# A change to a kernel

A Trainium2 kernel in Tile for eight cores. Each change is traced through the code before it is run; then its result is given, and at the end why.

## The inputs

From the reference program:

~~~python
kernel_name = 'mk_seq_preln_d2_jaxref_r8_9adbea'
~~~

The reference program's inputs, by name, type and shape, before any split over the cores:

~~~text
L0_attn_x: bfloat16 [8, 256, 128]
L0_attn_w_qkv: bfloat16 [384, 128]
L0_attn_w_out: bfloat16 [128, 128]
L0_ffn_w_gate_w: bfloat16 [128, 8]
L0_ffn_w_gate_b: bfloat16 [8]
L0_ffn_W1: bfloat16 [8, 128, 32]
L0_ffn_b1: bfloat16 [8, 32]
L0_ffn_W2: bfloat16 [8, 32, 128]
L0_ffn_b2: bfloat16 [8, 128]
L1_attn_w_kv_down: bfloat16 [128, 128]
L1_attn_w_kv_up: bfloat16 [128, 2048]
L1_attn_w_q: bfloat16 [128, 1024]
L1_attn_w_out: bfloat16 [1024, 128]
L1_ffn_w_in: bfloat16 [512, 128]
L1_ffn_w_out: bfloat16 [128, 256]
L1_ffn_w1: bfloat16 [512, 128]
L1_ffn_w2: bfloat16 [8, 128, 256]
L1_ffn_wg: bfloat16 [2, 128]
L1_ffn_we: bfloat16 [8, 128]
L1_ffn_gb: bfloat16 [2]
L1_ffn_eb: bfloat16 [8]
~~~

## The kernel

This version passes the check below.

~~~python
import ml_dtypes
import numpy as np
import concourse.bass as bass
import concourse.tile as tile
from concourse import bass_isa, mybir
F32 = mybir.dt.float32
BF16 = mybir.dt.bfloat16
I32 = mybir.dt.int32
ALU = mybir.AluOpType
ACT = mybir.ActivationFunctionType
AX = mybir.AxisListType
GROUPS = [list(range(8))]
NEG = -30000.0
def input_shard_spec():
    return {"L0_attn_x": (("core_a", "core_b", "hbm"), None, None)}
def _consts():
    p = np.arange(128)
    ident = np.eye(128)
    keep = (p[:, None] <= p[None, :]).astype(np.float64)
    neg = np.where(p[:, None] <= p[None, :], 0.0, -1e30)
    s = np.arange(256)
    w = np.where(s[:, None] > s[None, :], 1.0, 0.0) + np.where(s[:, None] == s[None, :], -512.0, 0.0)
    w0, w1 = w[0::2], w[1::2]
    bd = np.zeros((128, 16, 9))
    for h in range(16):
        bd[h * 8 : h * 8 + 8, h, :] = 1.0
    jm = np.zeros((128, 4))
    jm[p, (p // 8) % 4] = 1.0
    sel = np.zeros((128, 16))
    sel[p[:48], p[:48] % 16] = 1.0
    negkq = np.where(p[:, None] <= p[None, :], 0.0, NEG)
    parts = [ident, np.eye(128) - 1.0 / 128, jm, bd.reshape(128, 144), keep, neg, w0, w1, negkq, sel]
    names = ["ident", "cen", "jm", "bd", "keep", "neg", "w0", "w1", "negkq", "sel"]
    offs, o = {}, 0
    for n, a in zip(names, parts):
        offs[n] = (o, a.shape[1])
        o += a.shape[1]
    return np.concatenate(parts, 1).astype(ml_dtypes.bfloat16), offs
def bc(ap, axis, n):
    a = ap.unsqueeze(axis)
    shape = list(a.shape)
    shape[axis] = n
    return a.broadcast_to(shape)
def kernel(tc: tile.TileContext, ins: dict, outs: list) -> None:
    nc = tc.nc
    out = outs[0]
    cdata, offs = _consts()
    V, S, P, T = nc.vector, nc.scalar, nc.gpsimd, nc.tensor
    with (
        tc.sbuf_pool(name="cst", bufs=1) as cst,
        tc.sbuf_pool(name="act", bufs=1) as sb,
        tc.sbuf_pool(name="work", bufs=2) as wk,
        tc.psum_pool(name="ps", bufs=5) as psp,
        tc.psum_pool(name="px", bufs=1) as pxp,
        tc.psum_pool(name="pt", bufs=2) as ptp,
    ):
        def ps(shape, name, dtype=F32):
            return psp.tile(shape, dtype, name=name, tag="ps")
        def psx(shape, name, dtype=F32):
            return pxp.tile(shape, dtype, name=name, tag="px")
        def pst(shape, name, dtype=F32):
            return ptp.tile(shape, dtype, name=name, tag="pt")
        def mm(o, l, r, start=True, stop=True):
            return T.matmul(o, l, r, start=start, stop=stop, skip_group_check=True)
        def load(eng, name, shape, src):
            t = cst.tile(shape, BF16, name=name)
            eng.dma_start(out=t[:], in_=src)
            return t
        wz = cst.tile([128, 256], BF16, name="wz")
        V.memset(wz[:], 1.0)
        wps = []
        def warm(n):
            for _ in range(n):
                mm(wps[-1][:], wz[:, 0:128], wz[:])
        blk = lambda a: a.rearrange("(i p) d -> p i d", p=128)
        xb = load(nc.sync, "xb", [128, 2, 128], ins["L0_attn_x"][0, :, :].rearrange("(p i) d -> p i d", i=2))
        cc_dram = nc.inline_tensor(cdata, name="kconsts")
        cb = cst.tile([128, cdata.shape[1]], BF16, name="cb")
        c1 = offs["keep"][0]
        nc.scalar.dma_start(out=cb[:, 0:c1], in_=cc_dram[:, 0:c1])
        wqkv = load(nc.sync, "wqkv", [128, 3, 128], blk(ins["L0_attn_w_qkv"][:, :]))
        nc.scalar.dma_start(out=cb[:, c1:], in_=cc_dram[:, c1:])
        wo0 = load(nc.sync, "wo0", [128, 128], ins["L0_attn_w_out"][:, :])
        wdn = load(nc.sync, "wdn", [128, 128], ins["L1_attn_w_kv_down"][:, :])
        wq = load(nc.sync, "wq", [128, 1024], ins["L1_attn_w_q"][:, :])
        wup = load(nc.sync, "wup", [128, 2048], ins["L1_attn_w_kv_up"][:, :])
        wg0 = load(nc.gpsimd, "wg0", [128, 8], ins["L0_ffn_w_gate_w"][:, :])
        gb0 = load(nc.gpsimd, "gb0", [128, 8], ins["L0_ffn_w_gate_b"][:].unsqueeze(0).broadcast_to([128, 8]))
        w1e = load(nc.gpsimd, "w1e", [128, 8, 32], ins["L0_ffn_W1"][:, :, :].rearrange("e d h -> d e h"))
        w2e = load(nc.gpsimd, "w2e", [128, 2, 128], blk(ins["L0_ffn_W2"][:, :, :].flatten_outer_dims()))
        b1b = load(nc.gpsimd, "b1b", [128, 2], ins["L0_ffn_b1"][:, :].flatten().rearrange("(j p) -> p j", p=128))
        b2e = load(nc.gpsimd, "b2e", [8, 128], ins["L0_ffn_b2"][:, :])
        wo1 = load(nc.sync, "wo1", [128, 8, 128], blk(ins["L1_attn_w_out"][:, :]))
        win = cst.tile([128, 8, 128], BF16, name="win")
        nc.sync.dma_start(out=win[:, 0:4], in_=blk(ins["L1_ffn_w_in"][:, :]))
        nc.sync.dma_start(out=win[:, 4:8], in_=blk(ins["L1_ffn_w1"][:, :]))
        wof = load(nc.sync, "wof", [128, 256], ins["L1_ffn_w_out"][:, :])
        w2f = load(nc.sync, "w2f", [128, 8, 256], ins["L1_ffn_w2"][:, :, :].rearrange("e d h -> d e h"))
        wge = cst.tile([10, 128], BF16, name="wge")
        nc.gpsimd.dma_start(out=wge[0:2], in_=ins["L1_ffn_wg"][:, :])
        nc.gpsimd.dma_start(out=wge[2:10], in_=ins["L1_ffn_we"][:, :])
        b10 = cst.tile([128, 10], BF16, name="b10")
        nc.gpsimd.dma_start(out=b10[:, 0:2], in_=ins["L1_ffn_gb"][:].unsqueeze(0).broadcast_to([128, 2]))
        nc.gpsimd.dma_start(out=b10[:, 2:10], in_=ins["L1_ffn_eb"][:].unsqueeze(0).broadcast_to([128, 8]))
        def c(name):
            o, n = offs[name]
            return cb[:, o : o + n]
        ident = c("ident")
        RSQRT, EXP = "abs_reciprocal_sqrt_and_small", "exp_and_others"
        S.preload_act_table_set(RSQRT)
        eps = cst.tile([128, 1], F32, name="eps")
        V.memset(eps[:], 1e-5)
        ENG = {mybir.EngineType.PE, mybir.EngineType.DVE, mybir.EngineType.Activation, mybir.EngineType.Pool}
        ones = cst.tile([128, 1], BF16, name="ones")
        V.memset(ones[:], 1.0)
        ones32 = cst.tile([128, 1], F32, name="ones32")
        V.memset(ones32[:], 1.0)
        ident32 = cst.tile([128, 128], F32, name="ident32")
        jm = cst.tile([128, 4], F32, name="jm")
        def transposes(dst, srcs, eng, nrow=128):
            n = len(srcs)
            pt = pst([128, 8, 128], "ptr", BF16)
            for i, s_ in enumerate(srcs):
                T.transpose(pt[:, i, 0:nrow], s_, ident[0:nrow, 0:nrow])
            if eng is S:
                S.copy(dst, pt[:, 0:n, 0:nrow])
            else:
                eng.tensor_copy(dst, pt[:, 0:n, 0:nrow])
        def ln_tiles(nm):
            return [sb.tile([128, 2, k], F32, name=n + nm) for n, k in (("st", 6), ("mv", 2), ("rs", 1))]
        def ln_stats(xf, tiles):
            st, mv, rs = tiles
            for i in (0, 1):
                V.bn_stats(st[:, i, :], xf[i])
            for i in range(2):
                V.bn_aggr(mv[:, i, :], st[:, i, :])
            S.activation(rs[:], mv[:, :, 1:2], ACT.Abs_reciprocal_sqrt, bias=eps[:])
        def residual(x, xp, tiles):
            st, mv, rs = tiles
            for i in range(2):
                V.bn_stats(st[:, i, :], xp[i][:])
                S.copy(x[:, 1 - i, :], xp[1 - i][:])
            for i in range(2):
                V.bn_aggr(mv[:, i, :], st[:, i, :])
            S.activation(rs[:], mv[:, :, 1:2], ACT.Abs_reciprocal_sqrt, bias=eps[:])
        def ln_xn(xf, tiles):
            st, mv, rs = tiles
            xn = wk.tile([128, 2, 128], BF16, name="xn")
            for i in range(2):
                V.tensor_scalar(xn[:, i, :], xf[:, i, :], mv[:, i, 0:1], rs[:, i], ALU.subtract, ALU.mult)
            return xn
        def ln_T(xn, nm, split=True):
            xnT = sb.tile([128, 256], BF16, name="xnT_" + nm)
            xnTv = xnT[:].rearrange("d (p i) -> d i p", i=2)
            pts = [ps([128, 128], "ptx", BF16) for i in range(2)]
            for i in range(2):
                T.transpose(pts[i][:], xn[:, i, :], ident)
            for i in range(2):
                if i == 1 and split:
                    S.copy(xnTv[:, i, :], pts[i][:])
                else:
                    V.tensor_copy(xnTv[:, i, :], pts[i][:])
            return xnT
        def raw_logits(xf, x32, lp, w32, W):
            xp = ps([128, 2, 128], "xTp")
            for i in range(2):
                T.transpose(xp[:, i, :], xf[:, i, :], ident32[:])
            S.copy(x32[:], xp[:])
            warm(W)
            for i in range(2):
                mm(lp[:, i, :], x32[:, i, :], w32, i == 0)
        P.tensor_copy(ident32[:], ident)
        b1f = cst.tile([128, 2], F32, name="b1f")
        va = sb.tile([128, 2, 16, 65], BF16, name="va")
        P.memset(va[:, :, :, 64:65], 1.0)
        v1 = sb.tile([128, 2, 16, 9], BF16, name="v1")
        P.memset(v1[:, :, :, 8:9], 1.0)
        wqkvT = cst.tile([128, 3, 128], BF16, name="wqkvT")
        wdo = cst.tile([128, 2, 128], BF16, name="wdo")
        wdT, wo0T = wdo[:, 0], wdo[:, 1]
        wqT = cst.tile([128, 8, 128], BF16, name="wqT")
        wdkT = cst.tile([128, 8, 128], BF16, name="wdkT")
        am = cst.tile([128, 8, 2, 128], BF16, name="am")
        winT = cst.tile([128, 8, 128], BF16, name="winT")
        wofT = cst.tile([128, 2, 128], BF16, name="wofT")
        w2T = cst.tile([128, 2, 8, 128], BF16, name="w2T")
        wgeT = cst.tile([128, 10], BF16, name="wgeT")
        wgec = cst.tile([128, 10], F32, name="wgec")
        wp_w2 = []
        x2h = sb.tile([128, 2, 2, 128], BF16, name="x2h")
        def split_hi_lo(h, x):
            P.tensor_copy(h[:, 0], x[:])
            P.tensor_tensor(h[:, 1], x[:], h[:, 0], ALU.subtract)
        wdv = cst.tile([128, 2, 512], BF16, name="wdv")
        wgc = cst.tile([128, 8], F32, name="wgc")
        with tc.manual_schedule(engines=ENG):
            V.tensor_copy(jm[:], c("jm"))
            wps.append(psx([128, 256], "warm"))
            warm(13)
            wq_pt = pst([128, 3, 128], "ptr3", BF16)
            for i in range(3):
                T.transpose(wq_pt[:, i, :], wqkv[:, i, :], ident)
            warm(3)
            lna = ln_tiles("a0")
            ln_stats([xb[:, 0, :], xb[:, 1, :]], lna)
            S.preload_act_table_set(EXP)
            V.tensor_copy(wqkvT[:], wq_pt[:, 0:3, :])
            xn = ln_xn(xb, lna)
            xnT = ln_T(xn, "a0")
            warm(3)
            qk_ps = ps([128, 2, 256], "qkps")
            for j in (1, 0):
                mm(qk_ps[:, j, :], wqkvT[:, j, :], xnT[:])
            kv_ps = ps([128, 2, 2, 128], "kvps")
            for i in range(2):
                mm(kv_ps[:, i], xnT[:, i * 128 : i * 128 + 128], wqkvT[:, 1:3, :])
            phiT = sb.tile([128, 2, 256], BF16, name="phiT")
            qx = sb.tile([128, 4, 256], BF16, name="qx")
            eqk = sb.tile([128, 2, 256], BF16, name="eqk")
            rq = sb.tile([128, 256], F32, name="rq")
            phik = sb.tile([128, 128], BF16, name="phik")
            ekk = sb.tile([128, 128], BF16, name="ekk")
            S.activation(eqk[:, 1, :], qk_ps[:, 1, :], ACT.Exp)
            S.activation(rq[:], qk_ps[:, 0, :], ACT.Relu, scale=-1.0)
            S.activation(eqk[:, 0, :], rq[:], ACT.Exp, scale=-1.0)
            S.activation(rq[:, 0:128], kv_ps[:, 0, 0, :], ACT.Relu, scale=-1.0)
            S.activation(ekk[:], rq[:, 0:128], ACT.Exp, scale=-1.0)
            S.preload_act_table_set(RSQRT)
            V.tensor_scalar(eqk[:, 1, :], eqk[:, 1, :], 1.0, None, ALU.min)
            for j in (1, 0):
                V.scalar_tensor_tensor(phiT[:, j, :], qk_ps[:, j, :], 0.0, eqk[:, j, :], ALU.max, ALU.add)
            pt_wd = pst([128, 2, 128], "ptw", BF16)
            T.transpose(pt_wd[:, 0, :], wdn[:], ident)
            T.transpose(pt_wd[:, 1, :], wo0[:], ident)
            pt_wq = pst([128, 8, 128], "ptq", BF16)
            for j in range(8):
                T.transpose(pt_wq[:, j, :], wq[:, 128 * j : 128 * j + 128], ident)
            for j in range(4):
                if j == 3:
                    S.activation(qx[:, j, :], phiT[:, 0, :], ACT.Copy, scale=jm[:, j : j + 1])
                else:
                    V.tensor_scalar(qx[:, j, :], phiT[:, 0, :], jm[:, j : j + 1], None, ALU.mult)
            S.copy(v1[:, :, :, 0:8], kv_ps[:, :, 1, :].rearrange("p i (h e) -> p i h e", e=8))
            S.copy(wdo[:], pt_wd[:])
            V.scalar_tensor_tensor(phik[:], kv_ps[:, 0, 0, :], 0.0, ekk[:], ALU.max, ALU.add)
            at0 = sb.tile([128, 2, 16, 128], BF16, name="at0")
            keep = c("keep")
            def wdk(j):
                wp = pst([128, 4, 128], "wdkps")
                for u in range(4):
                    mm(wp[:, u, :], wup[:, 128 * (4 * j + u) : 128 * (4 * j + u) + 128], wdT)
                return wp
            def score(i, g):
                sp = ps([128, 4, 128], "scps")
                r = slice(32 * g, 32 * g + 32)
                mm(sp[:], phiT[r, 1, i * 128 : i * 128 + 128], qx[r, :, i * 128 : i * 128 + 128])
                return sp
            def masked(i, g, sp, how):
                dst = at0[:, i, 4 * g : 4 * g + 4, :]
                if how == "V":
                    V.tensor_tensor(dst, sp[:], bc(keep, 1, 4), ALU.mult)
                elif how == "M":
                    mm(sp[:], ident, bc(c("neg"), 1, 4), False, True)
                    S.activation(dst, sp[:], ACT.Relu)
                else:
                    S.copy(dst, sp[:])
                    P.affine_select(dst, dst, pattern=[[0, 4], [1, 128]], compare_op=ALU.is_ge, fill=0.0, base=0, channel_multiplier=-1)
            warm(5)
            u0 = [score(0, g) for g in range(4)]
            u11, u13 = score(1, 1), score(1, 3)
            masked(0, 0, u0[0], "V")
            masked(0, 1, u0[1], "P")
            masked(0, 2, u0[2], "V")
            masked(0, 3, u0[3], "P")
            V.tensor_copy(wqT[:], pt_wq[:])
            wpk = [wdk(0)]
            u10, u12 = score(1, 0), score(1, 2)
            masked(1, 1, u11, "P")
            masked(1, 3, u13, "P")
            masked(1, 0, u10, "V")
            masked(1, 2, u12, "V")
            P.tensor_copy(b1f[:], b1b[:])
            wpk.append(wdk(1))
            for j in range(2):
                S.copy(wdkT[:, 4 * j : 4 * j + 4, :], wpk[j][:])
            warm(4)
            s_ps = ps([128, 144], "sps")
            mm(s_ps[:], phik[:], v1[:, 0].rearrange("p h e -> p (h e)"))
            sbd = sb.tile([128, 144], BF16, name="sbd")
            V.tensor_tensor(sbd[:], s_ps[:], c("bd"), ALU.mult)
            oT = sb.tile([128, 256], BF16, name="oT")
            den = sb.tile([128, 2, 16], F32, name="den")
            o0 = sb.tile([128, 2, 16, 8], BF16, name="o0")
            def numer(i):
                nps = ps([128, 16, 9], "nps")
                for k, g in enumerate((0, 1, 2, 3) if i == 0 else (1, 3, 0, 2)):
                    for h in range(4 * g, 4 * g + 4):
                        mm(nps[:, h, :], at0[:, i, h, :], v1[:, i, h, :], k == 0 and h == 4 * g, i == 0)
                if i == 1:
                    mm(nps[:].rearrange("p h e -> p (h e)"), phiT[:, 0, 128:256], sbd[:], False, True)
                return nps
            def norm(i, nps):
                V.tensor_scalar(den[:, i], nps[:, :, 8], 1e-6, None, ALU.max)
                V.reciprocal(den[:, i], den[:, i])
                V.tensor_tensor(o0[:, i], nps[:, :, 0:8], bc(den[:, i], 2, 8), ALU.mult)
                pt = ps([128, 128], "pto", BF16)
                T.transpose(pt[:], o0[:, i].rearrange("p h e -> p (h e)"), ident)
                return pt
            def amul(par, j, eng):
                wp = pst([128, 4, 128], "amps")
                b = 64 * par
                for u in range(4):
                    mm(wp[:, u, :], wqT[b : b + 64, 4 * j + u, :], wdkT[b : b + 64, 4 * j + u, :])
                dst = am[:, 4 * j : 4 * j + 4, par, :]
                if eng is S:
                    S.activation(dst, wp[:], ACT.Copy, scale=0.125)
                else:
                    V.tensor_scalar(dst, wp[:], 0.125, None, ALU.mult)
            def dvmul(j, eng):
                wp = pst([128, 512], "wdvps")
                mm(wp[:], wdT, wup[:, 1024 + 512 * j : 1536 + 512 * j])
                if eng is S:
                    S.copy(wdv[:, j, :], wp[:])
                else:
                    V.tensor_copy(wdv[:, j, :], wp[:])
            n0 = numer(0)
            amul(0, 0, S)
            amul(1, 0, S)
            n1 = numer(1)
            gp = ps([128, 8], "gp")
            mm(gp[:], c("cen"), wg0[:])
            S.copy(wgc[:], gp[:])
            warm(3)
            pt0 = norm(0, n0)
            amul(0, 1, S)
            amul(1, 1, S)
            warm(3)
            pt1 = norm(1, n1)
            V.tensor_copy(oT[:, 0:128], pt0[:])
            V.tensor_copy(oT[:, 128:256], pt1[:])
            x1p = [ps([128, 128], "op0") for i in range(2)]
            for i in range(2):
                mm(x1p[i][:], ident, xb[:, i, :], True, False)
            warm(3)
            for i in range(2):
                mm(x1p[i][:], oT[:, i::2], wo0T, False, True)
            wp_win = pst([128, 8, 128], "ptwin", BF16)
            for j in range(8):
                T.transpose(wp_win[:, j, :], win[:, j, :], ident)
            x1 = sb.tile([128, 2, 128], F32, name="x1")
            lnb = ln_tiles("f0")
            residual(x1, x1p, lnb)
            S.preload_act_table_set("gelu_and_others")
            x32 = sb.tile([128, 2, 128], F32, name="x32_f0")
            lp = ps([128, 2, 8], "lgp")
            warm(2)
            xTp = ps([128, 2, 128], "xTp")
            for i in range(2):
                T.transpose(xTp[:, i, :], x1[:, i, :], ident32[:])
            S.copy(x32[:], xTp[:])
            x2p = [ps([128, 128], "f0ps") for i in range(2)]
            for i in range(2):
                mm(x2p[i][:], ident32[:], x1[:, i, :], True, False)
            V.tensor_copy(winT[:], wp_win[:])
            xn = ln_xn(x1, lnb)
            for i in range(2):
                mm(lp[:, i, :], x32[:, i, :], wgc[:], i == 0)
            rs = lnb[2]
            lg = sb.tile([128, 2, 8], F32, name="lg")
            top = sb.tile([128, 2, 8], F32, name="top")
            un = sb.tile([128, 2, 8], BF16, name="un")
            for i in range(2):
                V.scalar_tensor_tensor(lg[:, i, :], lp[:, i, :], rs[:, i], gb0[:], ALU.mult, ALU.add)
            lga = sb.tile([128, 9, 16], F32, name="lga")
            with tc.collective(replica_groups=GROUPS, shared_outs=[lga[:, 0:8, :]], sems=1) as cc:
                (recv,) = cc.sems
                inc = cc.remote_dma_broadcast_einops(lga[:, 0:8, :], lg[:].rearrange("p a b -> p (a b)"), remote_sem=recv, repeat="R p f -> S p R f")
                cc.wait_inc(recv, inc, acquire=[lga[:, 0:8, :]])
            xnT = ln_T(xn, "f0", False)
            for i in range(2):
                V.max(top[:, i, :], lg[:, i, :])
                V.tensor_scalar(un[:, i, :], lg[:, i, :], top[:, i, 1:2], None, ALU.is_lt)
            warm(2)
            h_ps = ps([128, 2, 256], "hps")
            hg = sb.tile([128, 2, 256], BF16, name="hg")
            for j in range(2):
                mm(h_ps[:, j, :], w1e[:, 4 * j : 4 * j + 4, :].rearrange("p e h -> p (e h)"), xnT[:])
            unx = sb.tile([128, 2, 8, 32], BF16, name="unx")
            hm = sb.tile([128, 2, 256], BF16, name="hm")
            sel8 = sb.tile([8, 256], BF16, name="sel8")
            flag = sb.tile([1, 1], F32, name="flag")
            few = sb.tile([1, 8], F32, name="few")
            x2 = sb.tile([128, 2, 128], F32, name="x2")
            lnc = ln_tiles("a1")
            vv = ps([128, 2, 256], "vv")
            v8 = ps([8, 256], "v8")
            def selection():
                for i in range(2):
                    for j in range(2):
                        mm(vv[:, j, :], unx[:, i, 4 * j : 4 * j + 4, :].rearrange("p e h -> p (e h)"), c("w%d" % i), j == 0 and i == 0, i == 1)
                for i in range(2):
                    mm(v8[:], un[:, i, :], c("w%d" % i), i == 0, i == 1)
            S.copy(unx[:, 0], bc(un[:, 0], 2, 32))
            for j in range(2):
                S.activation(hg[:, j, :], h_ps[:, j, :], ACT.Gelu, bias=b1f[:, j : j + 1])
            cnt_ps = pst([1, 8], "cntps")
            for i in range(2):
                mm(cnt_ps[:], ones[:], un[:, i, :], i == 0, i == 1)
            V.tensor_copy(unx[:, 1], bc(un[:, 1], 2, 32))
            V.tensor_scalar(few[:], cnt_ps[:], 128.0, None, ALU.is_lt, ALU.add, accum_out=flag[:])
            selection()
            rv = nc.values_load(flag[0:1, 0:1].bitcast(I32), min_val=0, max_val=2**30)
            with tc.If(rv > 0):
                S.preload_act_table_set(EXP)
                V.tensor_copy(lga[:, 8, :], lg[:].rearrange("p i e -> p (i e)"))
                la = lga[:].rearrange("p r (i e) -> p (r i) e", e=8)
                tpa = sb.tile([128, 18, 8], F32, name="tpa")
                gz = sb.tile([128, 18, 8], F32, name="gz")
                gs = sb.tile([128, 18], F32, name="gs")
                gm = sb.tile([128, 18, 8], F32, name="gm")
                for k in range(18):
                    V.max(tpa[:, k, :], la[:, k, :])
                V.tensor_tensor(gz[:], la, tpa[:, :, 0:1].broadcast_to([128, 18, 8]), ALU.subtract)
                S.activation(gz[:], gz[:], ACT.Exp)
                V.tensor_tensor(gm[:], la, tpa[:, :, 1:2].broadcast_to([128, 18, 8]), ALU.is_ge)
                V.tensor_reduce(gs[:], gz[:], AX.X, ALU.add)
                V.reciprocal(gs[:], gs[:])
                V.tensor_tensor(gm[:], gm[:], gz[:], ALU.mult)
                V.tensor_tensor(gm[:], gm[:], bc(gs[:], 2, 8), ALU.mult)
                dsum = sb.tile([128, 16], F32, name="dsum")
                V.tensor_reduce(dsum[:], gm[:, 0:16, :].rearrange("p (r i) e -> p (i e) r", i=2), AX.X, ALU.add)
                V.tensor_scalar(dsum[:], dsum[:], 1e-6, None, ALU.add)
                V.reciprocal(dsum[:], dsum[:])
                route = sb.tile([128, 16], F32, name="route")
                V.scalar_tensor_tensor(route[:], gm[:, 16:18, :].rearrange("p i e -> p (i e)"), 8.0, dsum[:], ALU.mult, ALU.mult)
                parts = sb.tile([128, 3, 16], BF16, name="parts")
                rest = sb.tile([128, 2, 16], F32, name="rest")
                V.tensor_copy(parts[:, 0, :], route[:])
                V.tensor_tensor(rest[:, 0, :], route[:], parts[:, 0, :], ALU.subtract)
                V.tensor_copy(parts[:, 1, :], rest[:, 0, :])
                V.tensor_tensor(rest[:, 1, :], rest[:, 0, :], parts[:, 1, :], ALU.subtract)
                V.tensor_copy(parts[:, 2, :], rest[:, 1, :])
                rt_ps = pst([48, 128], "rtps", BF16)
                T.transpose(rt_ps[:], parts[:].rearrange("p k c -> p (k c)"), ident)
                rT = sb.tile([48, 128], BF16, name="rT")
                V.tensor_copy(rT[:], rt_ps[:])
                junk = [sb.tile([128, 256], BF16, name="junk%d" % k) for k in range(2)]
                rank = [sb.tile([128, 2, 4], F32, name="rank%d" % k) for k in range(2)]
                for k in range(4):
                    rb = pst([128, 2, 256], "rb")
                    es_ = (2 * (k // 2) + 4 * (k % 2), 2 * (k // 2) + 4 * (k % 2) + 1)
                    for q, e_ in enumerate(es_):
                        for i in range(2):
                            hot = c("sel")[0:48, 8 * i + e_ : 8 * i + e_ + 1].broadcast_to([48, 128])
                            mm(rb[:, q, 128 * i : 128 * i + 128], hot, rT[:], q == 0 and i == 0, True)
                    for q, e_ in enumerate(es_):
                        for i in range(2):
                            r1 = route[:, 8 * i + e_ : 8 * i + e_ + 1]
                            acc = rank[k % 2][:, i, e_ % 4 : e_ % 4 + 1]
                            if k % 2 == 0:
                                V.tensor_scalar(junk[0][:], rb[:, q, :], r1, None, ALU.is_gt, ALU.add, accum_out=acc)
                            else:
                                S.activation(junk[1][:], rb[:, q, :], ACT.Sign, bias=r1, scale=-1.0, accum_out=acc)
                V.scalar_tensor_tensor(un[:, :, 0:4], rank[0][:], 127.5, un[:, :, 0:4], ALU.is_gt, ALU.max)
                V.scalar_tensor_tensor(un[:, :, 4:8], rank[1][:], -0.5, un[:, :, 4:8], ALU.is_lt, ALU.max)
                V.tensor_copy(unx[:], bc(un[:], 3, 32))
                selection()
            S.preload_act_table_set(RSQRT)
            for j in range(2):
                V.scalar_tensor_tensor(hm[:, j, :], vv[:, j, :], -384.0, hg[:, j, :], ALU.is_ge, ALU.mult)
            V.tensor_scalar(sel8[:], v8[:], -384.0, None, ALU.is_ge)
            warm(3)
            for j in range(2):
                for i in range(2):
                    mm(x2p[i][:], hm[:, j, i::2], w2e[:, j, :], False, False)
            for i in range(2):
                mm(x2p[i][:], sel8[:, i::2], b2e[:], False, True)
            wp_w2.append(pst([128, 8, 128], "ptw2", BF16))
            for e_ in range(8):
                T.transpose(wp_w2[0][:, e_, :], w2f[:, e_, 0:128], ident)
            residual(x2, x2p, lnc)
            dvmul(0, S)
            warm(4)
            xn = ln_xn(x2, lnc)
            xnT = ln_T(xn, "a1")
            V.tensor_copy(w2T[:, 0], wp_w2[0][:])
            S.preload_act_table_set(EXP)
            dvmul(1, S)
            split_hi_lo(x2h, x2)
        def ffn_weights(k):
            if k == 0:
                transposes(wgeT[:].unsqueeze(1), [wge[:]], V, nrow=10)
                gp = pst([128, 10], "gp1")
                mm(gp[:], c("cen"), wgeT[:])
                V.tensor_copy(wgec[:], gp[:])
            elif k == 1:
                transposes(w2T[:, 1], [w2f[:, e_, 128:256] for e_ in range(8)], V)
            elif k == 2:
                transposes(wofT[:], [wof[:, 128 * j : 128 * j + 128] for j in range(2)], V)
        gT = sb.tile([128, 16, 256], BF16, name="gT")
        e0 = sb.tile([128, 16, 256], BF16, name="e0")
        e1 = sb.tile([128, 16, 128], BF16, name="e1")
        gmm = []
        def gproj(h2, eng):
            gp_ = ps([128, 2, 256], "gps")
            for u in range(2):
                last = mm(gp_[:, u, :], am[:, h2, u, :], xnT[:])
            gmm.append(last.ins)
            if eng is S:
                S.copy(gT[:, 2 * h2 : 2 * h2 + 2, :], gp_[:])
            else:
                V.tensor_copy(gT[:, 2 * h2 : 2 * h2 + 2, :], gp_[:])
        def causal(a):
            P.affine_select(a, a, pattern=[[0, a.shape[1]], [1, 128]], compare_op=ALU.is_ge, fill=0.0, base=0, channel_multiplier=-1)
        def sc0(h2):
            p0 = ps([128, 2, 256], "t0")
            mm(p0[:], xnT[:, 0:128], gT[:, 2 * h2 : 2 * h2 + 2, :])
            S.activation(e0[:, 2 * h2 : 2 * h2 + 2, :], p0[:], ACT.Exp)
            causal(e0[:, 2 * h2 : 2 * h2 + 2, 0:128])
        def sc1(h4):
            p1 = psx([128, 4, 128], "t1")
            mm(p1[:], xnT[:, 128:256], gT[:, 4 * h4 : 4 * h4 + 4, 128:256])
            S.activation(e1[:, 4 * h4 : 4 * h4 + 4, :], p1[:], ACT.Exp)
            causal(e1[:, 4 * h4 : 4 * h4 + 4, :])
        def vproj(i, u):
            pv = ps([128, 8, 64], "pv")
            mm(pv[:].rearrange("p h d -> p (h d)"), xnT[:, 128 * i : 128 * i + 128], wdv[:, u, :])
            S.copy(va[:, i, 8 * u : 8 * u + 8, 0:64], pv[:])
        yb = sb.tile([128, 2, 16, 64], BF16, name="yb")
        yT = sb.tile([128, 8, 256], BF16, name="yT")
        rden = sb.tile([128, 2, 16], F32, name="rden")
        def pv_(i, h4, alloc=ps):
            yp = alloc([128, 4, 65], "yp")
            for u in range(4):
                h = 4 * h4 + u
                mm(yp[:, u, :], e0[:, h, 128 * i : 128 * i + 128], va[:, 0, h, :], u == 0, i == 0)
                if i == 1:
                    mm(yp[:, u, :], e1[:, h, :], va[:, 1, h, :], False, True)
            V.reciprocal(rden[:, i, 4 * h4 : 4 * h4 + 4], yp[:, :, 64])
            V.tensor_tensor(yb[:, i, 4 * h4 : 4 * h4 + 4, :], yp[:, :, 0:64], bc(rden[:, i, 4 * h4 : 4 * h4 + 4], 2, 64), ALU.mult)
        def ytrans(i, w, eng):
            pt = pst([128, 4, 128], "pty", BF16)
            for j in range(4):
                T.transpose(pt[:, j, :], yb[:, i, 8 * w + 2 * j : 8 * w + 2 * j + 2, :].rearrange("p h d -> p (h d)"), ident)
            dst = yT[:, 4 * w : 4 * w + 4, 128 * i : 128 * i + 128]
            if eng is None:
                last_pt.append(pt)
            elif eng is S:
                S.copy(dst, pt[:])
            else:
                V.tensor_copy(dst, pt[:])
        x3p = [None, None]
        last_pt = []
        def ident_x2(first):
            for i in range(2):
                if first:
                    x3p[i] = ps([128, 128], "op1")
                for k in range(2):
                    mm(x3p[i][:], ident, x2h[:, k, i, :], k == 0, False)
        def outproj1():
            for j in range(4):
                for i in range(2):
                    mm(x3p[i][:], yT[:, j, i::2], wo1[:, j, :], False, False)
        gproj(0, V)
        gproj(1, S)
        vproj(0, 0)
        for h4 in range(4):
            sc0(2 * h4)
            if h4 < 3:
                gproj(2 * h4 + 2, V)
                gproj(2 * h4 + 3, V)
            sc0(2 * h4 + 1)
            sc1(h4)
            with tc.issue_after(gmm[min(2 * h4 + 2, 7)]):
                ffn_weights(h4)
            if h4 == 0:
                vproj(1, 0)
            if h4 == 1:
                vproj(0, 1)
                vproj(1, 1)
            if h4:
                pv_(0, h4 - 1)
                pv_(1, h4 - 1)
            if h4 == 2:
                ytrans(0, 0, S)
                ytrans(1, 0, S)
        with tc.manual_schedule(engines=ENG - {mybir.EngineType.Pool}):
            pv_(0, 3)
            S.preload_act_table_set(RSQRT)
            wps.append(psx([128, 256], "warm2"))
            ident_x2(True)
            pv_(1, 3)
            outproj1()
            ytrans(0, 1, S)
            okd = sb.tile([128, 2, 16], F32, name="okd")
            oks = sb.tile([128, 1], F32, name="oks")
            flag2 = sb.tile([1, 1], I32, name="flag2")
            V.tensor_scalar(okd[:], rden[:], 1e20, None, ALU.is_lt)
            V.scalar_tensor_tensor(okd[:], rden[:], 1e-30, okd[:], ALU.is_gt, ALU.mult, accum_out=oks[:])
            warm(2)
            ok_ps = psx([1, 1], "okps")
            ytrans(1, 1, None)
            mm(ok_ps[:], oks[:], ones32[:])
            V.tensor_copy(yT[:, 4:8, 128:256], last_pt[0][:])
            V.tensor_scalar(flag2[:], ok_ps[:], 4095.5, None, ALU.is_lt)
        wps.append(psx([128, 256], "warm3"))
        x3 = sb.tile([128, 2, 128], F32, name="x3")
        x32f = sb.tile([128, 2, 128], F32, name="x32_f1")
        lp = ps([128, 2, 10], "lgp")
        lnf = ln_tiles("f1")
        def outproj2():
            for j in range(4, 8):
                for i in range(2):
                    mm(x3p[i][:], yT[:, j, i::2], wo1[:, j, :], False, j == 7)
        with tc.manual_schedule(engines=ENG):
            outproj2()
            rv2 = nc.values_load(flag2[0:1, 0:1], min_val=0, max_val=1)
            with tc.If(rv2 > 0):
                S.preload_act_table_set(EXP)
                s0 = sb.tile([128, 16, 256], F32, name="s0")
                s1 = sb.tile([128, 16, 128], F32, name="s1")
                m0 = sb.tile([128, 16, 256], F32, name="m0")
                m1 = sb.tile([128, 16, 128], F32, name="m1")
                for h2 in range(8):
                    p0 = ps([128, 2, 256], "r0")
                    mm(p0[:], xnT[:, 0:128], gT[:, 2 * h2 : 2 * h2 + 2, :], True, False)
                    mm(p0[:, :, 0:128], ident, bc(c("negkq"), 1, 2), False, True)
                    S.copy(s0[:, 2 * h2 : 2 * h2 + 2, :], p0[:])
                for h4 in range(4):
                    p1 = ps([128, 4, 128], "r1")
                    mm(p1[:], xnT[:, 128:256], gT[:, 4 * h4 : 4 * h4 + 4, 128:256], True, False)
                    mm(p1[:], ident, bc(c("negkq"), 1, 4), False, True)
                    V.tensor_copy(s1[:, 4 * h4 : 4 * h4 + 4, :], p1[:])
                flat = lambda t: t[:].rearrange("p a b -> p (a b)")
                P.partition_all_reduce(flat(m0), flat(s0), 128, bass_isa.ReduceOp.max)
                P.partition_all_reduce(flat(m1), flat(s1), 128, bass_isa.ReduceOp.max)
                V.tensor_tensor(m0[:, :, 128:256], m0[:, :, 128:256], m1[:], ALU.max)
                V.tensor_tensor(s0[:], s0[:], m0[:], ALU.subtract)
                V.tensor_tensor(s1[:], s1[:], m0[:, :, 128:256], ALU.subtract)
                S.activation(e0[:], s0[:], ACT.Exp)
                S.activation(e1[:], s1[:], ACT.Exp)
                for i in range(2):
                    for h4 in range(4):
                        pv_(i, h4, ps)
                    for w in range(2):
                        ytrans(i, w, V)
                ident_x2(False)
                outproj1()
                outproj2()
                S.preload_act_table_set(RSQRT)
            warm(3)
            residual(x3, x3p, lnf)
            S.preload_act_table_set("silu_and_others")
            xTp = ps([128, 2, 128], "xTp")
            for i in range(2):
                T.transpose(xTp[:, i, :], x3[:, i, :], ident32[:])
            warm(4)
            S.copy(x32f[:], xTp[:])
            x3h = sb.tile([128, 2, 2, 128], BF16, name="x3h")
            split_hi_lo(x3h, x3)
            xn = ln_xn(x3, lnf)
            xnT = ln_T(xn, "f1")
            for i in range(2):
                mm(lp[:, i, :], x32f[:, i, :], wgec[:], i == 0)
            rs = lnf[2]
            rl = sb.tile([128, 2, 10], F32, name="rl")
            for i in range(2):
                V.scalar_tensor_tensor(rl[:, i, :], lp[:, i, :], rs[:, i], b10[:], ALU.mult, ALU.add)
            dg = sb.tile([128, 2, 1], F32, name="dg")
            V.tensor_tensor(dg[:], rl[:, :, 1:2], rl[:, :, 0:1], ALU.subtract)
            off = sb.tile([128, 2, 2], F32, name="off")
            V.tensor_scalar(off[:, :, 0:1], dg[:], 0.0, NEG, ALU.is_gt, ALU.mult)
            V.tensor_scalar(off[:, :, 1:2], dg[:], 0.0, NEG, ALU.is_le, ALU.mult)
            z9 = sb.tile([128, 2, 9], F32, name="z9")
            V.scalar_tensor_tensor(z9[:, :, 8], dg[:, :, 0], -1.0, dg[:, :, 0], ALU.mult, ALU.min)
            le = sb.tile([128, 2, 2, 4], F32, name="le")
            V.tensor_tensor(le[:], rl[:, :, 2:10].rearrange("p i (g k) -> p i g k", g=2), bc(off[:], 3, 4), ALU.add)
            lv = le[:].rearrange("p i g k -> p i (g k)")
            tp = sb.tile([128, 2, 8], F32, name="tp")
            for i in range(2):
                V.max(tp[:, i, :], lv[:, i, :])
            V.tensor_tensor(z9[:, :, 0:8], lv, tp[:, :, 0:1].broadcast_to([128, 2, 8]), ALU.subtract)
            wse = sb.tile([128, 2, 8], F32, name="wse")
            V.tensor_tensor(wse[:], lv, tp[:, :, 1:2].broadcast_to([128, 2, 8]), ALU.is_ge)
            hh = sb.tile([128, 2, 2, 256], BF16, name="hh")
            ha, hb, sa = [None, None], [None, None], [None, None]
            for w in (1, 0):
                ha[w] = ps([128, 2, 256], "ha")
                hb[w] = ps([128, 2, 256], "hb")
                sa[w] = sb.tile([128, 2, 256], BF16, name="sa%d" % w)
                for u in range(2):
                    mm(ha[w][:, u, :], winT[:, 4 * w + u, :], xnT[:])
                for u in range(2):
                    mm(hb[w][:, u, :], winT[:, 4 * w + 2 + u, :], xnT[:])
            S.activation(sa[1][:], ha[1][:], ACT.Silu)
            V.tensor_tensor(hh[:, 1], hb[1][:], sa[1][:], ALU.mult)
            th = sb.tile([128, 2, 9], F32, name="th")
            S.activation(th[:], z9[:], ACT.Tanh, scale=-0.5)
            S.activation(sa[0][:], ha[0][:], ACT.Silu)
            dn = sb.tile([128, 2, 9], F32, name="dn")
            V.tensor_scalar(dn[:], th[:], 1.0, None, ALU.add)
            V.reciprocal(dn[:], dn[:])
            es = sb.tile([128, 2], F32, name="es")
            V.tensor_reduce(es[:], dn[:, :, 0:8], AX.X, ALU.add)
            V.scalar_tensor_tensor(wse[:], dn[:, :, 0:8], -0.5, wse[:], ALU.add, ALU.mult)
            V.scalar_tensor_tensor(es[:], es[:], -4.0, dn[:, :, 8], ALU.add, ALU.mult)
            V.reciprocal(es[:], es[:])
            V.scalar_tensor_tensor(wse[:], wse[:], 0.5, bc(es[:], 2, 8), ALU.mult, ALU.mult)
            xo = sb.tile([128, 2, 128], BF16, name="xo")
            fp = ps([128, 2, 128], "f1ps")
            for i in range(2):
                for k in range(2):
                    mm(fp[:, i, :], ident, x3h[:, k, i, :], i == 0 and k == 0, False)
            prod = sb.tile([128, 2, 8, 128], BF16, name="prod")
            yps = {}
            for i in range(2):
                for u in range(2):
                    yps[i, u] = ps([128, 4, 128], "yps")
                    for j in range(2):
                        mm(yps[i, u][:], hh[:, 1, j, i::2], w2T[:, j, 4 * u : 4 * u + 4, :], j == 0, j == 1)
            for i in range(2):
                V.tensor_tensor(prod[:, i, 0:4, :], yps[i, 0][:], bc(wse[:, i, 0:4], 2, 128), ALU.mult)
                V.tensor_tensor(prod[:, i, 4, :], yps[i, 1][:, 0, :], wse[:, i, 4:5].broadcast_to([128, 128]), ALU.mult)
                for e_ in range(1, 4):
                    S.activation(prod[:, i, 4 + e_, :], yps[i, 1][:, e_, :], ACT.Copy, scale=wse[:, i, 4 + e_ : 5 + e_])
                if i == 0:
                    V.tensor_tensor(hh[:, 0], hb[0][:], sa[0][:], ALU.mult)
            for i in range(2):
                for e_ in range(8):
                    mm(fp[:, i, :], ident, prod[:, i, e_, :], False, False)
                for j in range(2):
                    mm(fp[:, i, :], hh[:, 0, j, i::2], wofT[:, j, :], False, j == 1)
            S.copy(xo[:, 0, :], fp[:, 0, :])
            V.tensor_copy(xo[:, 1, :], fp[:, 1, :])
        every = sb.tile([128, 8, 256], BF16, name="every")
        with tc.collective(replica_groups=GROUPS, shared_outs=[every[:]], sems=1) as cc:
            (recv,) = cc.sems
            inc = cc.remote_dma_broadcast_einops(every[:], xo[:].rearrange("p a b -> p (a b)"), remote_sem=recv, repeat="R p f -> S p R f")
            cc.wait_inc(recv, inc, acquire=[every[:]])
        nc.sync.dma_start(out=out[:, :, :].rearrange("b (p i) d -> p b (i d)", i=2), in_=every[:])
~~~

## The check

Each version is built for the chip and then run in the instruction-level simulator with its race detector on. The run must end, and the outputs must be finite and agree with the reference within bounds. A version can fail by a data race, a semaphore race, a deadlock, NaN or inf, wrong values, a read of memory that it has not written, or a refusal by the build. The simulator fills memory that was never written with NaN and refuses most reads of bytes that still belong to an earlier tile. Tile gives a tile its slot at its first write; tiles of one tag take their slots in the order in which the code first writes them, while other ready work may be reordered; a deadlock over slots is found when the kernel is built.

## Change 1, to the kernel above

~~~diff
--- before.py
+++ after.py
@@ -225,7 +225,6 @@
             S.activation(eqk[:, 0, :], rq[:], ACT.Exp, scale=-1.0)
             S.activation(rq[:, 0:128], kv_ps[:, 0, 0, :], ACT.Relu, scale=-1.0)
             S.activation(ekk[:], rq[:, 0:128], ACT.Exp, scale=-1.0)
-            S.preload_act_table_set(RSQRT)
             V.tensor_scalar(eqk[:, 1, :], eqk[:, 1, :], 1.0, None, ALU.min)
             for j in (1, 0):
                 V.scalar_tensor_tensor(phiT[:, j, :], qk_ps[:, j, :], 0.0, eqk[:, j, :], ALU.max, ALU.add)
@@ -283,6 +282,7 @@
             wpk.append(wdk(1))
             for j in range(2):
                 S.copy(wdkT[:, 4 * j : 4 * j + 4, :], wpk[j][:])
+            S.preload_act_table_set(RSQRT)
             warm(4)
             s_ps = ps([128, 144], "sps")
             mm(s_ps[:], phik[:], v1[:, 0].rearrange("p h e -> p (h e)"))
@@ -312,7 +312,9 @@
                 for u in range(4):
                     mm(wp[:, u, :], wqT[b : b + 64, 4 * j + u, :], wdkT[b : b + 64, 4 * j + u, :])
                 dst = am[:, 4 * j : 4 * j + 4, par, :]
-                if eng is S:
+                if eng is None:
+                    late.append((dst, wp))
+                elif eng is S:
                     S.activation(dst, wp[:], ACT.Copy, scale=0.125)
                 else:
                     V.tensor_scalar(dst, wp[:], 0.125, None, ALU.mult)
@@ -323,46 +325,41 @@
                     S.copy(wdv[:, j, :], wp[:])
                 else:
                     V.tensor_copy(wdv[:, j, :], wp[:])
+            late = []
             n0 = numer(0)
+            n1 = numer(1)
             amul(0, 0, S)
-            amul(1, 0, S)
-            n1 = numer(1)
             gp = ps([128, 8], "gp")
             mm(gp[:], c("cen"), wg0[:])
             S.copy(wgc[:], gp[:])
-            warm(3)
             pt0 = norm(0, n0)
-            amul(0, 1, S)
-            amul(1, 1, S)
-            warm(3)
+            amul(1, 0, S)
             pt1 = norm(1, n1)
             V.tensor_copy(oT[:, 0:128], pt0[:])
             V.tensor_copy(oT[:, 128:256], pt1[:])
             x1p = [ps([128, 128], "op0") for i in range(2)]
             for i in range(2):
                 mm(x1p[i][:], ident, xb[:, i, :], True, False)
-            warm(3)
+            warm(2)
             for i in range(2):
                 mm(x1p[i][:], oT[:, i::2], wo0T, False, True)
-            wp_win = pst([128, 8, 128], "ptwin", BF16)
-            for j in range(8):
-                T.transpose(wp_win[:, j, :], win[:, j, :], ident)
             x1 = sb.tile([128, 2, 128], F32, name="x1")
             lnb = ln_tiles("f0")
             residual(x1, x1p, lnb)
-            S.preload_act_table_set("gelu_and_others")
             x32 = sb.tile([128, 2, 128], F32, name="x32_f0")
             lp = ps([128, 2, 8], "lgp")
             warm(2)
             xTp = ps([128, 2, 128], "xTp")
             for i in range(2):
                 T.transpose(xTp[:, i, :], x1[:, i, :], ident32[:])
+            amul(0, 1, None)
             S.copy(x32[:], xTp[:])
+            S.preload_act_table_set("gelu_and_others")
             x2p = [ps([128, 128], "f0ps") for i in range(2)]
             for i in range(2):
                 mm(x2p[i][:], ident32[:], x1[:, i, :], True, False)
-            V.tensor_copy(winT[:], wp_win[:])
             xn = ln_xn(x1, lnb)
+            xnT = ln_T(xn, "f0", False)
             for i in range(2):
                 mm(lp[:, i, :], x32[:, i, :], wgc[:], i == 0)
             rs = lnb[2]
@@ -376,7 +373,6 @@
                 (recv,) = cc.sems
                 inc = cc.remote_dma_broadcast_einops(lga[:, 0:8, :], lg[:].rearrange("p a b -> p (a b)"), remote_sem=recv, repeat="R p f -> S p R f")
                 cc.wait_inc(recv, inc, acquire=[lga[:, 0:8, :]])
-            xnT = ln_T(xn, "f0", False)
             for i in range(2):
                 V.max(top[:, i, :], lg[:, i, :])
                 V.tensor_scalar(un[:, i, :], lg[:, i, :], top[:, i, 1:2], None, ALU.is_lt)
@@ -409,6 +405,7 @@
             V.tensor_copy(unx[:, 1], bc(un[:, 1], 2, 32))
             V.tensor_scalar(few[:], cnt_ps[:], 128.0, None, ALU.is_lt, ALU.add, accum_out=flag[:])
             selection()
+            V.tensor_scalar(late[0][0], late[0][1][:], 0.125, None, ALU.mult)
             rv = nc.values_load(flag[0:1, 0:1].bitcast(I32), min_val=0, max_val=2**30)
             with tc.If(rv > 0):
                 S.preload_act_table_set(EXP)
@@ -469,21 +466,18 @@
             for j in range(2):
                 V.scalar_tensor_tensor(hm[:, j, :], vv[:, j, :], -384.0, hg[:, j, :], ALU.is_ge, ALU.mult)
             V.tensor_scalar(sel8[:], v8[:], -384.0, None, ALU.is_ge)
+            amul(1, 1, S)
             warm(3)
             for j in range(2):
                 for i in range(2):
                     mm(x2p[i][:], hm[:, j, i::2], w2e[:, j, :], False, False)
             for i in range(2):
                 mm(x2p[i][:], sel8[:, i::2], b2e[:], False, True)
-            wp_w2.append(pst([128, 8, 128], "ptw2", BF16))
-            for e_ in range(8):
-                T.transpose(wp_w2[0][:, e_, :], w2f[:, e_, 0:128], ident)
             residual(x2, x2p, lnc)
             dvmul(0, S)
             warm(4)
             xn = ln_xn(x2, lnc)
             xnT = ln_T(xn, "a1")
-            V.tensor_copy(w2T[:, 0], wp_w2[0][:])
             S.preload_act_table_set(EXP)
             dvmul(1, S)
             split_hi_lo(x2h, x2)
@@ -493,9 +487,10 @@
                 gp = pst([128, 10], "gp1")
                 mm(gp[:], c("cen"), wgeT[:])
                 V.tensor_copy(wgec[:], gp[:])
-            elif k == 1:
-                transposes(w2T[:, 1], [w2f[:, e_, 128:256] for e_ in range(8)], V)
-            elif k == 2:
+                transposes(winT[:], [win[:, j, :] for j in range(8)], V)
+            elif k < 3:
+                transposes(w2T[:, k - 1], [w2f[:, e_, 128 * k - 128 : 128 * k] for e_ in range(8)], V)
+            else:
                 transposes(wofT[:], [wof[:, 128 * j : 128 * j + 128] for j in range(2)], V)
         gT = sb.tile([128, 16, 256], BF16, name="gT")
         e0 = sb.tile([128, 16, 256], BF16, name="e0")
@@ -650,16 +645,16 @@
                 S.preload_act_table_set(RSQRT)
             warm(3)
             residual(x3, x3p, lnf)
-            S.preload_act_table_set("silu_and_others")
             xTp = ps([128, 2, 128], "xTp")
             for i in range(2):
                 T.transpose(xTp[:, i, :], x3[:, i, :], ident32[:])
             warm(4)
             S.copy(x32f[:], xTp[:])
+            S.preload_act_table_set("silu_and_others")
             x3h = sb.tile([128, 2, 2, 128], BF16, name="x3h")
             split_hi_lo(x3h, x3)
             xn = ln_xn(x3, lnf)
-            xnT = ln_T(xn, "f1")
+            xnT = ln_T(xn, "f1", False)
             for i in range(2):
                 mm(lp[:, i, :], x32f[:, i, :], wgec[:], i == 0)
             rs = lnf[2]
~~~

### Trace

1. The diff, hunk by hunk.
 - `S.preload_act_table_set(RSQRT)` moves from after the `ekk` Exp to after the `wdkT` copies.
 - `amul` gains a branch `eng is None` that appends `(dst, wp)` to `late`.
 - The attention tail is reordered: `numer(1)` precedes `amul(0, 0, S)`, `amul(1, 0, S)` follows `norm(0)`, warms shrink, the `wp_win` transposes go, `amul(0, 1, None)` follows the `xTp` transposes, the gelu preload follows the `x32` copy, and the `f0` `ln_T` moves before the `lp` matmuls.
 - The late copy into `am[:, 4:8, 0, :]` goes to VectorE before `values_load`.
 - `amul(1, 1, S)` moves after the If, and `wp_w2` loses its tile.
 - `ffn_weights` now makes `winT` at k=0, `w2T[:, 0]` at 1, `w2T[:, 1]` at 2 and `wofT` at 3.
 - In the last block the silu preload moves after `x32f`, and the `f1` `ln_T` takes `split=False`.

2. Activation tables. Does any function run under a wrong set? With the RSQRT load delayed, ScalarE runs Exp, then `S.activation(qx..., ACT.Copy, ...)` and plain copies, then the load. The next rsqrt is in `residual(x1, ...)`, after it. The Trainium skill page on ScalarE activation LUTs states that copy is filler in every set. The gelu load now follows the `x1` rsqrt and the `x32` copy, and both Gelu calls come after it. The silu load follows the `x3` rsqrt and precedes `sa[1]`. Each function has its set.

3. Tag "pt", two slots, in the first manual block. First writes run: `wq_pt`, `pt_wd`, `pt_wq`, `wdk(0)`, `wdk(1)`, amul(0,0), amul(1,0), amul(0,1), `cnt_ps`, then in the If `rt_ps` and four `rb`, then amul(1,1), dvmul 0, dvmul 1.
 - amul(0,0) needs a `wdk` slot. Both are read by the two `S.copy(wdkT...)`, which ScalarE has ahead of everything new. amul(0,0) also reads `wdkT`, so this is the same wait.
 - amul(1,0) takes the other slot. Its TensorE work sits after the `pt0` transpose, which waits on `norm(0)` on VectorE, and that waits only on `n0`.
 - amul(0,1) takes amul(0,0)'s slot, freed by the ScalarE copy queued before `residual`.

4. Can the held tile of amul(0,1) block `cnt_ps`? It stays live until `V.tensor_scalar(late[0][0], late[0][1][:], 0.125, ...)`. `cnt_ps` needs the other slot, released by the amul(1,0) copy on ScalarE, which is before `x1`. VectorE then reads `cnt_ps` for `few`, and next the late tile. Neither read waits on later TensorE work, since `selection()` writes only `vv` and `v8`. Both slots are therefore releasable before the branch. Inside the If, `rt_ps` and the `rb` tiles find two free slots; each `rb` is read before its successor's reuse. Closed on either path.

5. Tag "ps", five slots. `s_ps`, `n0`, `n1`, `gp`, `pto0` fill five. `pto1` takes the slot of `s_ps`, freed by `sbd`. `x1p[0]` and `x1p[1]` take those of `n0` and `n1`, freed by the two `norm` calls, both ahead on VectorE. `xTp` takes `gp`'s after `wgc`. `x2p[0]` and `x2p[1]` take the `pto` slots after the `oT` copies.
 The order after that is new: `ptx0`, `ptx1`, then `lp`, because `lp` gets its slot at its first matmul. The `ptx` tiles take the `x1p` slots, released by `residual`; `lp` takes `xTp`'s after the `x32` copy. Live now: two `x2p`, two `ptx`, `lp`, exactly five.

6. Does `h_ps` find a slot? VectorE runs `ln_xn`, then both `xnTv` copies, then the two `lg` operations. The copies need only the transposes, which precede the `lp` matmuls on TensorE. So `h_ps` and `vv` take the `ptx` slots, and `v8` takes `lp`'s after `lg`. No instruction waits on one queued behind it. The five are then `x2p` twice, `h_ps`, `vv`, `v8`, and the later `a1` `ptx` tiles take slots freed by Gelu and by the `hm` reads.

7. Data for the moved multiplies. amul(0,1) reads `wqT[0:64, 4+u]` and `wdkT[0:64, 4+u]` for u=0..3; `wqT` is copied by VectorE before `wdk(0)`, and `wdkT[:, 4:8]` comes from `wpk[1]`. Its output, 4×128 fp32 = 2048 bytes, is one bank. The late operation writes `am[:, 4:8, 0, :]` as bf16 in SBUF from PSUM, legal on VectorE. amul(1,1) reads partitions 64..127 and writes `am[:, 4:8, 1, :]`. All four quarters of `am` are written before `gproj(0)`. `late` is bound before the first call, and only one entry is appended, so `late[0]` is right.

8. Accumulation bits. `x2p` is opened by `ident32` with start=True and closed after the If. Could amul(1,1), whose matmuls all have start=True, clear its bits? The Trainium skill page on PSUM limits that clearing to the 2 KiB bank written, and amul(1,1) lies in the "pt" pool, a different bank. Within its own bank the four column blocks never accumulate, so later clears do no harm. `ptx` also goes to other banks than `x2p`. Row tiles 0 and 64 never share a live bank, as each `amul` has its own tile. Slot reuse waits for the ScalarE or VectorE reader.

9. `ffn_weights`. At k=0 a third "pt" tile follows `ptr` and `gp1`: eight bf16 transposes, 8×128×2 = 2048 bytes, one bank, copied to all of `winT`. At k=1 the slice is `0:128` into `w2T[:, 0]`; at k=2 it is `128:256` into `w2T[:, 1]`; at k=3 two transposes of `wof` fill `wofT`. Indices k-1 are 0 and 1, so nothing is lost.
 `issue_after` uses `gmm[2]`, `gmm[4]`, `gmm[6]`, `gmm[7]`; at h4=3 the list already holds eight, the last appended at h4=2. At h4=3 `wofT` follows `ytrans(0,0)` and `ytrans(1,0)`, whose tiles ScalarE frees without any need of `wofT`. No cycle forms.

10. Readers of the moved weights: `winT`, `w2T` and `wofT` are first read in the last block, through tracked tiles. The empty `wp_w2` list is no longer indexed. `ln_T` with `split=False` writes both halves of `xnT_f1` from VectorE, even and odd columns. For `f0`, `xnT` now precedes the collective, which touches only `lg` and `lga`.

11. Weighing. The riskiest new access is the held PSUM tile of amul(0,1), across `cnt_ps` and up to the If; it is closed by the `late[0]` read standing before `values_load`. The exact five-slot fit of `ptx` and `lp` is closed by the VectorE copies ahead of `h_ps`. Arithmetic is unchanged. A pass is forecast.

Verdict before the run: it passes the check (chance of passing: 90 in 100).

### Result

The version passed the check.

## Why change 1 passed

A near version deadlocked:

~~~text
concourse.bass_interp.DeadlockException: Deadlock detected!
Tile rtps_552 (needed by I-507, BassTileConditionalBlock from kernel.py::411) is waiting for a slot of tag 'pt' of pool 'pt' (bufs=2); only 1 of that tag's slots is held (by amps_488), but this control-flow block can't start until as many are free as its body uses.
If the tiles on a line above must be live at the same time, raise bufs= for their tag or give some of them another tag.
Core 0, ins I-605, InstLoadActFuncSet from kernel.py::466 deadlocked waiting for instruction I-507, BassTileConditionalBlock from kernel.py::411 to start in instruction I-605
[cut]
~~~

From that version to this one:

~~~diff
--- before.py
+++ after.py
@@ -407,5 +407,4 @@
             selection()
             V.tensor_scalar(late[0][0], late[0][1][:], 0.125, None, ALU.mult)
-            amul(1, 1, None)
             rv = nc.values_load(flag[0:1, 0:1].bitcast(I32), min_val=0, max_val=2**30)
             with tc.If(rv > 0):
@@ -468,5 +467,5 @@
                 V.scalar_tensor_tensor(hm[:, j, :], vv[:, j, :], -384.0, hg[:, j, :], ALU.is_ge, ALU.mult)
             V.tensor_scalar(sel8[:], v8[:], -384.0, None, ALU.is_ge)
-            S.activation(late[1][0], late[1][1][:], ACT.Copy, scale=0.125)
+            amul(1, 1, S)
             warm(3)
             for j in range(2):
~~~

The riskiest place is the branch `with tc.If(rv > 0):`. Its body uses five "pt" tiles (`rt_ps`, then the four `rb` tiles), and "pt" has `bufs=2`. By the message, the block cannot start until as many slots are free as its body uses, so no "pt" tile may stay held across it.

In this version two lines keep that true. `V.tensor_scalar(late[0][0], late[0][1][:], 0.125, None, ALU.mult)` reads the held amul(0,1) tile before `values_load`, and `amul(1, 1, S)` stands after the If, with its ScalarE copy directly behind its matmuls.

The near version wrote `amul(1, 1, None)` before `values_load` and read that tile only after the branch, with `S.activation(late[1][0], late[1][1][:], ACT.Copy, scale=0.125)`. The message matches: `rtps_552` waits for tag 'pt', one slot is held by `amps_488` (by its name an `amul` tile, and amul(1,1)'s is the only one read after the block), and the conditional block cannot start. The reader of the held tile follows the block, so neither moves. The rule comes from the message. The build stopped there, so nothing of the near version reaches a chip.

The trace in hindsight. The forecast was right. Step 4 decided it: it releases both "pt" slots before the branch. Its "Inside the If, `rt_ps` and the `rb` tiles find two free slots" is the very condition in the message, though the step did not state that the block reserves them before it starts. Step 5's "exactly five" counts two `x2p`, two `ptx` and `lp`, which recounts to five. Step 6's "`h_ps` and `vv` take the `ptx` slots" recounts too: `x2p` twice, `h_ps`, `vv`, `v8` make five. The pass settles the slot doubts of steps 3 to 6 for the checker; behaviour on the chip was not run.

To carry over. When a change defers the read of a PSUM tile past other work in a `tc.manual_schedule` region that lists the reader's engine, check that the read stands before any `tc.If` whose body does not use that tile but uses every slot of the same tag, since by the message the block starts only when those slots are free.
